# A change to a kernel

A Trainium2 kernel in raw Bass. Each change is traced through the code before it is run; then its result is given, and at the end why.

## The inputs

The reference program's inputs, by name, type and shape:

~~~text
L0_attn_x: float32 [2, 2048, 512]
L0_attn_Wq: float32 [512, 2048]
L0_attn_Wk: float32 [512, 2048]
L0_attn_Wv: float32 [512, 2048]
L0_attn_Wa: float32 [512, 16]
L0_attn_ba: float32 [16]
L0_attn_Wb: float32 [512, 16]
L0_attn_bb: float32 [16]
L0_attn_Wg: float32 [512, 2048]
L0_attn_Wo: float32 [2048, 512]
L0_attn_qcw: float32 [2048, 4]
L0_attn_qcb: float32 [2048]
L0_attn_kcw: float32 [2048, 4]
L0_attn_kcb: float32 [2048]
L0_attn_vcw: float32 [2048, 4]
L0_attn_vcb: float32 [2048]
L0_attn_ln_w: float32 [128]
L0_attn_ln_b: float32 [128]
L0_ffn_topk_idx: int32 [2, 256, 4]
L0_ffn_topk_weight: float32 [2, 256, 4]
L0_ffn_gate_weight: float32 [16, 352, 512]
L0_ffn_up_weight: float32 [16, 352, 512]
L0_ffn_down_weight: float32 [16, 512, 352]
~~~

## The kernel

This version passes the check below. Parts that the changes do not touch are left out, as marked.

~~~python
from contextlib import ExitStack
import concourse.bass as bass
import concourse.mybir as mybir
F32 = mybir.dt.float32
F32R = mybir.dt.float32r
I32 = mybir.dt.int32
ALU = mybir.AluOpType
ACT = mybir.ActivationFunctionType
P = 128
B, T, HID = 2, 2048, 512
H, D = 16, 128
KS = 4
NT = B * T
KC = HID // P
C = 128
G = 4
GT = G * C
GROUPS = T // GT
NG = NT // GT
NH = B * H
E, I, TOPK = 16, 352, 4
# ... lines 22 to 25 left out
TB = 32
# ... lines 27 to 52 left out
def wait(eng, sem, value):
    if isinstance(value, int) and value <= 0:
        return
    eng.wait_ge(sem, value)
# ... lines 57 to 62 left out
def program(nc, x, Wq, Wk, Wv, Wab, bab, Wg, Wo, taps, ln_w, ln_b, topk_idx, topk_weight, gate_up, down, out):
    with ExitStack() as ctx:
# ... lines 65 to 78 left out
        bank = [ctx.enter_context(nc.psum_tensor(f"bank{i}", [P, 512], F32)) for i in range(8)]
# ... lines 80 to 83 left out
def prepare(nc, bank, ident, pow_half, moe, inputs, xT_d, gates_d):
    x_rows, Wab, bab, topk_idx, topk_weight, gate_up, down = inputs
    xT_hi_d, xT_lo_d = xT_d
    DOWN, PREP = (bank[4], bank[5], bank[2], bank[3]), bank[6:8]
    NM = len(IC)
    TT = GT // P
    with ExitStack() as ctx:
# ... lines 91 to 126 left out
        scale = sb("scale", [H, G, C])
# ... lines 128 to 168 left out
        def _(sp):
# ... lines 170 to 182 left out
            def store(g):
                hi, lo = parts(g)
                wait(sp, hi_done, g * TT + TT)
                sp.dma_start(xT_hi_d[bass.ds(g, 1)].rearrange("o p k t -> (o p) k t"), hi[:].bitcast(F32))\
# ... lines 187 to 189 left out
                sp.dma_start(xT_lo_d[bass.ds(g, 1)].rearrange("o p k t -> (o p) k t"), lo[:].bitcast(F32))\
# ... lines 191 to 198 left out
                sp.dma_start(gates_d[3][bass.ds(g, 1)].rearrange("o h t -> (o h) t"), scale[:].rearrange("h c t -> h (c t)"))\
# ... lines 200 to 219 left out
        def _(pool):
# ... lines 221 to 236 left out
            def low(g, tiles):
                hi, lo = parts(g)
                for i in tiles:
                    cols = slice(i * P, (i + 1) * P)
# ... lines 241 to 243 left out
                    pool.tensor_tensor(lo[:, :, cols], xT[:, :, cols], hi[:, :, cols].bitcast(F32),
                                       ALU.subtract).then_inc(lo_done, 1)
            deviation(0)
            low(0, range(TT))
            cut_low(0, 0)
            def turn(j, group=True):
                for q in range(2):
# ... lines 251 to 259 left out
                    if group and q == 1:
                        low(j, range(TT))
# ... lines 262 to 265 left out
        def _(dve):
# ... lines 267 to 288 left out
            def gammas(g):
# ... lines 290 to 295 left out
                dve.tensor_scalar(scale[:], gam[:, :, 0:C], -S_K, None, ALU.mult).then_inc(scale_done, 1)
# ... lines 297 to 345 left out
        def _(act):
            def cut_high(e, q):
                wait(act, gu_loaded, 16 * e + 16)
                act.activation(gu_hi[:, q], gu_raw[:], ACT.Copy).then_inc(gu_hi_done, 1)
                wait(act, dn_loaded, 32 * e + 32)
                act.activation(dn_hi[:, q], dn_raw[:], ACT.Copy).then_inc(dn_hi_done, 1)
            def take(g, tiles):
                for i in tiles:
# ... lines 354 to 357 left out
                    cols = slice(i * P, (i + 1) * P)
                    tile = PREP[i % 2][:, :].rearrange("p (k n) -> p k n", k=KC)
                    wait(act, turned, g * TT + i + 1)
                    act.activation(xT[:, :, cols], tile, ACT.Copy)
                    act.activation(parts(g)[0][:, :, cols], tile, ACT.Copy).then_inc(hi_done, 1)
# ... lines 363 to 370 left out
            def turn(j, group=True):
                for q in range(2):
                    e = 2 * j + q
                    for m in range(NM):
# ... lines 375 to 380 left out
                        act.activation(h_hi[0:n, m], h[0:n, m], ACT.Copy).then_inc(h_hi_done, 1)
# ... lines 382 to 390 left out
        def _(pe):
# ... lines 392 to 410 left out
            def turn(j, group=True):
                for q in range(2):
# ... lines 413 to 415 left out
                    for m in range(NM):
# ... lines 417 to 420 left out
                        for u in range(2):
                            dst = bank[2 * (m % 2) + u][0:n, :]
                            cols = slice(u * I + i0, u * I + i0 + n)
                            for k in range(KC):
                                pe.matmul(dst, gu_hi[:, q, k, cols], x_hi[:, k], start=(k == 0), stop=False)
                                pe.matmul(dst, gu_hi[:, q, k, cols], x_lo[:, k], start=False, stop=False)
                                last = pe.matmul(dst, gu_lo[:, q, k, cols], x_hi[:, k], start=False,
# ... lines 428 to 434 left out
                    for m in range(NM):
# ... lines 436 to 440 left out
                        for t in range(TT):
                            dst, rows = DOWN[t][:], slice(t * P, (t + 1) * P)
                            pe.matmul(dst, h_hi[0:n, m, rows], dn_hi[0:n, q, m], start=(m == 0), stop=False)
                            pe.matmul(dst, h_hi[0:n, m, rows], dn_lo[0:n, q, m], start=False, stop=False)
                            last = pe.matmul(dst, h_lo[0:n, m, rows], dn_hi[0:n, q, m], start=False,
# ... lines 446 to 453 left out
def heads(nc, bank, ident, pow_half, xT_hi_d, xT_lo_d, gates_d, oT_d, weights, taps, ln_w, ln_b):
    NPROJ = len(weights)
    alpha_d, beta_d, gamma_d, scale_d = gates_d
    with ExitStack() as ctx:
# ... lines 458 to 462 left out
        same_c = sb("same_c", [P, TB])
        mask_c = sb("mask_c", [P, len(LEVELS), TB])
# ... lines 465 to 482 left out
        scale = sb("scale_c", [P, 2, G])
# ... lines 484 to 487 left out
        LT = sb("LT", [P, GROUPS, G, C])
        diag = sb("diag", [P, G, TB])
# ... lines 490 to 494 left out
        TTb = sb("TTb", [P, 2, G, TB])
        Tnb = sb("Tnb", [P, 2, G, TB])
        Yb = sb("Yb", [P, G, TB])
        Tn64 = sb("Tn64", [2 * TB, G, 2 * TB])
        MT = sb("MT", [P, G, 2 * TB])
        TT = sb("TT", [P, 2, G, C])
# ... lines 501 to 503 left out
        S = sb("S", [P, D])
# ... lines 505 to 514 left out
        PJ, WL, WH, TR, CO = bank[0:3], bank[3], bank[4], bank[5], bank[6:8]
# ... lines 516 to 524 left out
        scale_loaded = [sem(f"scale_loaded{i}") for i in range(2)]
        o_stored = sem("o_stored")
        proj_done = sem("proj_done")
        a_done = sem("a_done")
        step_done = sem("step_done")
        late_done = sem("late_done")
        l_done = sem("l_done")
        spread_done = sem("spread_done")
        chain_done = sem("chain_done")
        k_turned = sem("k_turned")
        v_turned = sem("v_turned")
        o_turned = sem("o_turned")
        carried = sem("carried")
        silu_done = sem("silu_done")
        tanh_done = sem("tanh_done")
        lb_done = sem("lb_done")
        mt32_done = sem("mt32_done")
        tt64_done = sem("tt64_done")
        mt64_done = sem("mt64_done")
        tt128_done = sem("tt128_done")
        tap_done = sem("tap_done")
        gate_done = sem("gate_done")
        w_done = sem("w_done")
        v_done = sem("v_done")
        oT_done = sem("oT_done")
        whi_done = sem("whi_done")
        wlo_done = sem("wlo_done")
        tap_copied = sem("tap_copied")
        decay_done = sem("decay_done")
        sel_built = sem("sel_built")
        lt_done = sem("lt_done")
        diag_done = sem("diag_done")
        lc_done = sem("lc_done")
        lx_done = sem("lx_done")
        at_done = sem("at_done")
        yb_done = sem("yb_done")
        tt_done = sem("tt_done")
        tn_done = sem("tn_done")
        tn64_done = sem("tn64_done")
        k_done = sem("k_done")
        r_done = sem("r_done")
        s_done = sem("s_done")
        conv_done = sem("conv_done")
        stats_done = sem("hstats_done")
        mv_done = sem("hmv_done")
        veps_done = sem("hveps_done")
        o_copied = sem("o_copied")
        on_done = sem("on_done")
        solve_done = sem("solve_done")
        t8_done = sem("t8_done")
        placed = sem("placed")
        tn_placed = sem("tn_placed")
        diag_b_done = sem("diag_b_done")
        q_gamma_done = sem("q_gamma_done")
        rstd_done = sem("hrstd_done")
        oG_done = sem("oG_done")
        block = ctx.enter_context(nc.Block())
        def turns(eng, turn):
            turn(eng, -1, 1, False, False, False, True, False)
            turn(eng, -1, 2, False, False, True, True, False)
            turn(eng, -1, 3, False, True, True, True, False)
            for g in range(GROUPS):
                turn(eng, 0, g, True, True, True, True, g > 0)
            with nc.Fori(1, NH - 1, engines=bass.OrderedEngineSet([eng.engine]), hint_back_edge=True) as hh:
                for g in range(GROUPS):
                    turn(eng, hh, g, True, True, True, True, True)
            for g in range(GROUPS):
                turn(eng, NH - 1, g, True, g < 3, g < 2, g < 1, True)
            turn(eng, NH, 0, False, False, False, False, True)
        def counter(hh, g):
            def at(per, d, c=0):
                return hh * (GROUPS * per) + ((g + d) * per + c)
            return at
        def chunk(c):
# ... lines 599 to 604 stand in the diff
            return (hh * (GROUPS // 2)) * 16 + (g // 2 + 1) * 16
        @block.sync
        def _(sp):
            def load_x(b, g):
                group = b * GROUPS + g
                sp.dma_start(x_hi[:, :, g * GT:(g + 1) * GT].bitcast(F32), xT_hi_d[group]).then_inc(x_loaded[g], 16)
                sp.dma_start(x_lo[:, :, g * GT:(g + 1) * GT].bitcast(F32), xT_lo_d[group]).then_inc(x_loaded[g], 16)
            def load_w(i, h):
                sp.dma_start(w_raw[:, i], weights[i][:, bass.ds(h * D, D)].rearrange("(k p) n -> p k n", p=P))\
                  .then_inc(w_loaded[i], 16)
            def load_tap(h):
                sp.dma_start(tap_next[:], taps[bass.ds(h, 1)].rearrange("o p (i j) -> (o p) i j", i=3))\
                  .then_inc(tap_loaded, 16)
            batch = [0]
            def gate_row(src, hh, g):
                b = hh // H if isinstance(hh, int) else batch[0]
                return src.rearrange("g h t -> (g h) t")[bass.ds(hh + (b * (GROUPS - 1) + g) * H, 1)]
            def load_alpha(hh, g):
                q = g % 2
                sp.dma_start(alpha[:, q], gate_row(alpha_d, hh, g).to_broadcast([P, GT])).then_inc(alpha_loaded[q], 16)
            def load_beta(hh, g):
                q = g % 2
                sp.dma_start(beta[:, q], gate_row(beta_d, hh, g).rearrange("o (c p) -> p (o c)", p=P),
                             allow_slow_non_contiguous=True).then_inc(beta_loaded[q], 16)
            def load_gamma(hh, g):
                q = g % 2
                sp.dma_start(gamma[:, q].rearrange("p c t -> p (c t)"),
                             gate_row(gamma_d, hh, g).to_broadcast([P, G * (1 + C)])).then_inc(gamma_loaded[q], 16)
            def load_scale(hh, g):
                q = g % 2
                sp.dma_start(scale[:, q], gate_row(scale_d, hh, g).rearrange("o (c p) -> p (o c)", p=P),
                             allow_slow_non_contiguous=True).then_inc(scale_loaded[q], 16)
            def turn(hh, g, x_next=None, after_next=True):
                at = counter(hh, g)
                after = (hh, g + 1) if g < 3 else (hh + 1, 0)
                later = (hh + 1, g + 1) if g < 3 else (hh + 2, 0)
                if not (isinstance(hh, int) and after[0] >= NH):
                    wait(sp, s_done, at(4, 0, 1))
                    load_gamma(*after)
                    wait(sp, r_done, at(4, 0))
                    load_scale(*after)
                if not (isinstance(hh, int) and later[0] >= NH):
                    sp.wait_ge(diag_b_done, at(1, 4))
                    load_beta(*later)
                    sp.wait_ge(decay_done, at(1, 4))
                    load_alpha(*later)
                if not (isinstance(hh, int) and hh == 0 and g == 0):
                    sp.wait_ge(oG_done, at(1, 0))
                    where, gw = (hh, g - 1) if g > 0 else (hh - 1, 3)
                    sp.dma_start(oT_d[bass.ds(where, 1), :, gw * GT:(gw + 1) * GT].rearrange("o p t -> (o p) t"), oG[:])\
                      .then_inc(o_stored, 16)
                if g == 2 and after_next:
                    h2 = (hh + 2) & (H - 1)
                    h2 = fixed(sp, h2, H - 1)
                    for i in range(NPROJ):
                        sp.wait_ge(wlo_done, hh * NPROJ + (NPROJ + i + 1))
                        load_w(i, h2)
                    sp.wait_ge(tap_copied, hh + 2)
                    load_tap(h2)
                if x_next is not None:
                    sp.wait_ge(proj_done, NPROJ * ((H - 1) * GROUPS + x_next + 1))
                    load_x(1, x_next)
            sp.dma_start(lnw[:], ln_w).then_inc(ln_loaded, 16)
            sp.dma_start(lnb[:], ln_b).then_inc(ln_loaded, 16)
            load_w(0, 0)
            load_x(0, 0)
            load_tap(0)
            for i in range(1, NPROJ):
                load_w(i, 0)
            for g in range(2):
                load_beta(0, g)
                load_alpha(0, g)
            load_gamma(0, 0)
            load_scale(0, 0)
# ... lines 679 to 718 left out
        def _(pool):
            n = 0
            full = [oT[:, l * P:(l + 1) * P] for l in range(len(LEVELS))]
            for tile in (none[:], TT[:], Tn64[:], oT[:], decay[:, :, :, 0:1]):
# ... lines 723 to 753 left out
            def turn(pool, hh, g, chain, late, inv, proj, ln):
                at = counter(hh, g)
                par, cur = (g + 1) % 2, g % 2
                for s in range(STEPS):
# ... lines 758 to 772 left out
                    if inv and s == T8P_AT:
# ... lines 774 to 776 left out
                        pool.tensor_tensor(TTb[:, cur].rearrange("p c (q t) -> p c q t", t=SB),
                                           Tc[:].rearrange("p c (o t) -> p c o t", o=1).to_broadcast([P, G, TB // SB, SB]),
                                           same_c[:].rearrange("p (c q t) -> p c q t", c=1, t=SB)
                                           .to_broadcast([P, G, TB // SB, SB]), ALU.mult).then_inc(t8_done, 1)
# ... lines 781 to 783 left out
                    if late and s == QG_AT:
                        pool.wait_ge(silu_done, at(3, 1, 2))
                        pool.wait_ge(gamma_loaded[par], row_loads(hh, g + 1))
                        wait(pool, chain_done, at(12, 0))
                        pool.tensor_tensor(q_gamma[:, par].rearrange("p (c t) -> p c t", c=G),
                                           qT[:, par].rearrange("p (c t) -> p c t", c=G),
                                           gamma[:, par, :, 1:1 + C], ALU.mult).then_inc(q_gamma_done, 1)
# ... lines 791 to 800 left out
        def _(dve):
# ... lines 802 to 808 left out
            dve.tensor_reduce(same_c[:], same[:].rearrange("p (q t) -> p t q", t=TB), mybir.AxisListType.X, ALU.add)\
               .then_inc(compact_built, 1)
            for l in range(len(LEVELS)):
                dve.tensor_reduce(mask_c[:, l], oT[:, l * P:(l + 1) * P].rearrange("p (q t) -> p t q", t=TB),
                                  mybir.AxisListType.X, ALU.add).then_inc(compact_built, 1)
            dve.wait_ge(compact_built, 1 + len(LEVELS))
            def turn(dve, hh, g, chain, late, inv, proj, ln):
                at = counter(hh, g)
                par, cur = (g + 1) % 2, g % 2
                for s in range(STEPS):
                    if late and s == AT_AT:
                        dve.wait_ge(a_done, at(1, 2))
                        dve.wait_ge(decay_done, at(1, 2))
                        wait(dve, chain_done, at(12, 0))
                        dve.tensor_tensor(AT[:, par], WL[:].rearrange("p (c t) -> p c t", c=G),
                                          decay[:, par, :, 1:1 + C], ALU.mult).then_inc(at_done, 1)
                    if g == 1 and s == 0 and proj and has_next(hh):
                        dve.wait_ge(tap_loaded, (hh + 2) * 16)
                        dve.wait_ge(silu_done, at(3, 3))
                        dve.tensor_copy(tap[:], tap_next[:]).then_inc(tap_copied, 1)
                    if ln and s == BN_AT:
                        dve.wait_ge(o_copied, at(4, 0))
                        wait(dve, on_done, at(4, -1))
                        for c in range(G):
                            dve.bn_stats(stats[:, c], o[:, (g - 1) % 2, c]).then_inc(stats_done, 1)
                    if ln and s == K_AT:
                        dve.wait_ge(stats_done, at(4, 0))
                    if late and s == K_AT:
                        dve.wait_ge(k_turned, at(1, 2))
                        dve.tensor_tensor(k_rows[:, par], TR[:].rearrange("p (c d) -> p c d", c=G),
                                          decay[:, par, :, C:C + 1].to_broadcast([P, G, D]), ALU.mult).then_inc(k_done, 1)
                    if chain and s in CHAIN:
                        k = CHAIN[s]
                        c, r = k // 3, k % 3
                        if r == 0:
                            dve.wait_ge(chain_done, at(12, 0, k + 1))
                            if c == 0:
                                dve.wait_ge(v_done, at(1, 1))
                                dve.wait_ge(scale_loaded[cur], row_loads(hh, g))
                            dve.scalar_tensor_tensor(out=R[:], in0=CO[c % 2][:, 0:D], scalar=scale[:, cur, c:c + 1],
                                                     in1=v_rows[:, cur, c], op0=ALU.mult, op1=ALU.add).then_inc(r_done, 1)
                        if r == 2:
                            dve.wait_ge(chain_done, at(12, 0, k + 1))
                            dve.wait_ge(s_done, at(4, 0, c + 1))
                            if g == 3 and c == 3:
                                dve.memset(S[:], 0.0).then_inc(s_done, 1)
                            else:
                                dve.scalar_tensor_tensor(out=S[:], in0=S[:], scalar=gamma[:, cur, c, C:C + 1],
                                                         in1=CO[c % 2][:, 2 * D:3 * D], op0=ALU.mult, op1=ALU.add)\
                                   .then_inc(s_done, 1)
                    if inv and s == T8_AT:
                        dve.wait_ge(t8_done, at(1, 3))
                        wait(dve, late_done, at(LATE_PER, 1))
                        dve.transpose(Tnb[:, cur], TTb[:, cur]).then_inc(tn_done, 1)
                    if inv and s in YB_AT:
                        l = YB_AT[s]
                        dve.wait_ge(step_done, at(4, 2, 2 * l + 1))
                        dve.tensor_tensor(Yb[:], WL[:, 0:G * TB].rearrange("p (c t) -> p c t", c=G),
                                          mask_c[:, l].rearrange("p (c t) -> p c t", c=1).to_broadcast([P, G, TB]),
                                          ALU.mult).then_inc(yb_done, 1)
                    if inv and s in TT_AT:
                        l = TT_AT[s]
                        dve.wait_ge(step_done, at(4, 2, 2 * l + 2))
                        dve.tensor_tensor(TTb[:, cur], TTb[:, cur], WL[:, 0:G * TB].rearrange("p (c t) -> p c t", c=G),
                                          ALU.subtract).then_inc(tt_done, 1)
                        dve.wait_ge(tt_done, at(2, 2, l + 1))
                        dve.transpose(Tnb[:, cur], TTb[:, cur]).then_inc(tn_done, 1)
                    if ln and s == AGGR_AT:
                        for c in range(G):
                            dve.bn_aggr(mv[:, c], stats[:, c]).then_inc(mv_done, 1)
                        dve.wait_ge(mv_done, at(4, 0))
                        dve.tensor_scalar(veps[:], mv[:, :, 1], EPS, None, ALU.add).then_inc(veps_done, 1)
                    if ln and s == ON_AT:
                        dve.wait_ge(rstd_done, at(1, 0))
                        wait(dve, o_turned, at(1, -1))
                        for c in range(G):
                            dve.tensor_scalar(on[:, c], o[:, (g - 1) % 2, c], mv[:, c, 0:1], rstd[:, c:c + 1],
                                              ALU.subtract, ALU.mult).then_inc(on_done, 1)
                    if late and s == TN64_AT:
                        dve.wait_ge(tt64_done, at(2, 1, 1))
                        wait(dve, late_done, at(LATE_PER, 1))
                        dve.transpose(Tn64[TB:2 * TB, :, 0:TB], TT[0:TB, par, :, TB:2 * TB]).then_inc(tn64_done, 1)
                    if proj and s in CONV_AT:
                        i, j = CONV_AT[s]
                        if j == 0:
                            dve.wait_ge(tap_done, at(3, 3, i + 1))
                        else:
                            dve.wait_ge(conv_done, at(9, 3, 3 * i + j))
                        to = slice(KS - 2 - j, KS - 2 - j + GT)
                        dve.scalar_tensor_tensor(out=conv[i][:, to], in0=PJ[PJ_OF[(g + 3) % 4][i]][:],
                                                 scalar=tap[:, i, j + 1:j + 2], in1=conv[i][:, to],
                                                 op0=ALU.mult, op1=ALU.add).then_inc(conv_done, 1)
                    if proj and s == DECAY_AT:
                        dve.wait_ge(alpha_loaded[par], row_loads(hh, g + 3))
                        dve.wait_ge(diag_b_done, at(1, 4))
                        wait(dve, k_done, at(1, 2))
                        wait(dve, at_done, at(1, 2))
                        for c in range(G):
                            last = dve.tensor_tensor_scan(decay[:, par, c, 1:1 + C], alpha[:, par, chunk(c)], diag_b[:, c],
                                                          0.0, ALU.mult, ALU.add)
                        last.then_inc(decay_done, 1)
                    if proj and s == LT_AT:
                        dve.wait_ge(l_done, at(1, 4))
                        dve.wait_ge(decay_done, at(1, 4))
                        wait(dve, late_done, at(LATE_PER, 0))
                        dve.scalar_tensor_tensor(out=LT[:, (g + 3) % 4], in0=TR[:].rearrange("p (c t) -> p c t", c=G),
                                                 scalar=S_K * S_K, in1=decay[:, par, :, 0:C], op0=ALU.mult, op1=ALU.mult)\
                           .then_inc(lt_done, 1)
                    if proj and s == DIAG_AT:
                        dve.wait_ge(lt_done, at(1, 4))
                        wait(dve, lc_done, at(1, 3))
                        for q in range(P // TB):
                            dve.tensor_tensor(diag[quad(q)], LT[quad(q), (g + 3) % 4, :, quad(q)],
                                              same_c[quad(q)].rearrange("p (c t) -> p c t", c=1).to_broadcast([TB, G, TB]),
                                              ALU.mult).then_inc(diag_done, 1)
                        dve.wait_ge(diag_done, at(4, 4))
                        wait(dve, lx_done, at(1, 3))
                        dve.tensor_reduce(Lc[:], diag[:].rearrange("p c (q t) -> p c t q", t=SB), mybir.AxisListType.X,
                                          ALU.add).then_inc(lc_done, 1)
                    if proj and s == LX_AT:
                        dve.wait_ge(lc_done, at(1, 4))
                        wait(dve, spread_done, at(1, 3))
                        dve.tensor_tensor(Lx[:], Lc[:].rearrange("p c (t o) -> p c t o", o=1).to_broadcast([P, G, SB, SB]),
                                          sel[:].rearrange("p c (o i) -> p c o i", o=1).to_broadcast([P, G, SB, SB]),
                                          ALU.mult).then_inc(lx_done, 1)
            turns(dve, turn)
        @block.scalar
        def _(act):
            act.wait_ge(built, BUILT)
            act.wait_ge(compact_built, 1 + len(LEVELS))
            act.wait_ge(ln_loaded, 32)
            def cut_high(i, loads):
                act.wait_ge(w_loaded[i], loads)
                act.activation(w_hi[:, i], w_raw[:, i], ACT.Copy).then_inc(whi_done, 1)
            for i in range(NPROJ):
                cut_high(i, 16)
# ... lines 945 to 951 stand in the diff
                        wait(act, v_turned, at(1, 1))
                        act.activation(vT[:, cur], conv[2][:, 0:GT], ACT.Silu, bias=tap[:, 2, KS:KS + 1])\
                           .then_inc(silu_done, 1)
                        act.wait_ge(proj_done, at(NPROJ, 3))
                        wait(act, oG_done, at(1, -1))
                        act.activation(gT[:, (g + 2) % 4], PJ[PJ_OF[(g + 2) % 4][3]][:], ACT.Tanh, scale=0.5)\
                           .then_inc(tanh_done, 1)
                    if s == GATE_AT and inv:
                        act.wait_ge(tanh_done, at(1, 3))
                        act.activation(gT[:, (g + 2) % 4], gT[:, (g + 2) % 4], ACT.Copy, scale=0.5, bias=0.5)\
                           .then_inc(gate_done, 1)
                    if proj and s == DIAGB_AT:
                        act.wait_ge(beta_loaded[par], row_loads(hh, g + 3))
                        wait(act, decay_done, at(1, 3))
                        for c in range(G):
                            last = act.activation(diag_b[:, c], ident[:, 0], ACT.Copy, scale=beta[:, par, c:c + 1])
                        last.then_inc(diag_b_done, 1)
                    if late and s in PLACE_AT:
                        act.wait_ge(tt_done, at(2, 2))
                        wait(act, chain_done, at(12, 0))
                        for q in PLACE_AT[s]:
                            act.activation(TT[quad(q), par, :, quad(q)], TTb[quad(q), par], ACT.Copy).then_inc(placed, 1)
                    if late and s == TN_PLACE_AT:
                        act.wait_ge(tn_done, at(3, 2))
                        wait(act, late_done, at(LATE_PER, 1))
                        for q in (0, 1):
                            act.activation(Tn64[quad(q), :, quad(q)], Tnb[quad(q), par], ACT.Copy).then_inc(tn_placed, 1)
                    if late and s in LATE_COPY:
                        k = LATE_COPY[s]
# ... lines 981 to 996 stand in the diff
                        act.activation(Wc[:], CO[k // 3 % 2][:, D:2 * D], ACT.Copy, scale=S_K).then_inc(w_done, 1)
                    if s in O_AT and (chain if O_AT[s] < 3 else ln):
                        c, back = O_AT[s], 1 if O_AT[s] == 3 else 0
                        act.wait_ge(s_done, at(4, -back, c + 2))
                        if c == 0:
                            wait(act, on_done, at(4, -1))
                        act.activation(o[:, (g - back) % 2, c], CO[c % 2][:, 3 * D:], ACT.Copy).then_inc(o_copied, 1)
                    if proj and s == LB_AT:
                        act.wait_ge(spread_done, at(1, 4))
                        wait(act, t8_done, at(1, 3))
                        act.activation(Lb[:].rearrange("p c t i -> p (c t i)"), TR[:, 0:G * SB * SB], ACT.Copy)\
                           .then_inc(lb_done, 1)
                    if proj and s in TAP_AT:
                        i = TAP_AT[s]
                        ahead = (g + 3) % 4
                        act.wait_ge(proj_done, at(NPROJ, 3, i + 1))
                        if i == 0:
                            act.wait_ge(tap_copied, (hh + 1) + (1 if g >= 1 else 0))
                        wait(act, silu_done, at(3, 2, i + 1))
                        wait(act, conv_done, at(9, 2, 3 * i + 3))
                        before = none[:] if ahead == 0 else conv[i][:, GT:GT + KS - 1]
                        act.activation(conv[i][:, 0:KS - 1], before, ACT.Copy).then_inc(carried, 1)
                        act.wait_ge(carried, at(3, 3, i + 1))
                        act.activation(conv[i][:, KS - 1:], PJ[PJ_OF[ahead][i]][:], ACT.Copy, scale=tap[:, i, 0:1])\
                           .then_inc(tap_done, 1)
                    if late and s == VROWS_AT:
                        act.wait_ge(v_turned, at(1, 2))
                        wait(act, r_done, at(4, 0))
                        act.activation(v_rows[:, par], TR[:].rearrange("p (c d) -> p c d", c=G), ACT.Copy)\
                           .then_inc(v_done, 1)
                    if proj and s == KSILU_AT:
                        act.wait_ge(conv_done, at(9, 3, 3))
                        wait(act, chain_done, at(12, 0))
                        act.activation(kT[:, (g + 3) % 4], conv[0][:, 0:GT], ACT.Silu, bias=tap[:, 0, KS:KS + 1])\
                           .then_inc(silu_done, 1)
                    if proj and s == QSILU_AT:
                        act.wait_ge(conv_done, at(9, 3, 6))
                        wait(act, q_gamma_done, at(1, 2))
                        wait(act, a_done, at(1, 2))
                        act.activation(qT[:, par], conv[1][:, 0:GT], ACT.Silu, bias=tap[:, 1, KS:KS + 1])\
                           .then_inc(silu_done, 1)
                    if ln and s == OT_AT:
                        act.wait_ge(o_turned, at(1, 0))
                        wait(act, oG_done, at(1, -1))
                        act.activation(oT[:], TR[:], ACT.Identity, bias=lnb[:, 0:1], scale=lnw[:, 0:1])\
                           .then_inc(oT_done, 1)
                    if proj and (g, s) in CUT_AT and has_next(hh):
                        i = CUT_AT[g, s]
                        act.wait_ge(proj_done, hh * (GROUPS * NPROJ) + (3 * NPROJ + i + 1))
                        cut_high(i, (hh + 2) * 16)
            turns(act, turn)
        @block.tensor
        def _(pe):
            def turn(pe, hh, g, chain, late, inv, proj, ln):
                at = counter(hh, g)
                par, cur = (g + 1) % 2, g % 2
                ahead = (g + 3) % 4
                sent = [0]
                def bank_waits(i):
                    back, user = PJ_FREED[ahead][i]
                    if user == 3:
                        wait(pe, tanh_done, at(1, 4 - back))
                    else:
                        wait(pe, conv_done, at(9, 3 - back, 3 * user + 3))
                def project_some(n):
                    cols = slice(ahead * GT, ahead * GT + GT)
                    for _ in range(n):
                        i, j = divmod(sent[0], 3 * KC)
                        k, part = divmod(j, 3)
                        sent[0] += 1
                        dst = PJ[PJ_OF[ahead][i]][:]
                        if j == 0:
                            bank_waits(i)
                            if i == 0:
                                pe.wait_ge(x_loaded[ahead], (((hh + (1 if g >= 1 else 0)) >> 4) + 1) * 32)
                            pe.wait_ge(wlo_done, (hh + (1 if g >= 1 else 0)) * NPROJ + (i + 1))
                        a, b = ((w_hi, x_hi), (w_hi, x_lo), (w_lo, x_hi))[part]
                        last = pe.matmul(dst, a[:, i, k], b[:, k, cols], start=(j == 0), stop=(j == 3 * KC - 1))
                        if j == 3 * KC - 1:
                            last.then_inc(proj_done, 1)
                def visit_waits(v):
                    if inv and v in (0, 2):
                        pe.wait_ge(tn_done, at(3, 2, v // 2 + 1))
                        if v == 0 and late:
                            pe.wait_ge(at_done, at(1, 2))
                    if inv and v in (1, 3):
# ... lines 1083 to 1097 stand in the diff
                        for c in range(G):
                            for q in range(P // TB):
                                w = WL[quad(q), c * TB:(c + 1) * TB]
                                if v in (0, 2):
                                    last = pe.matmul(w, LT[quad(q), (g + 2) % 4, c, quad(q)], Tnb[quad(q), cur, c],
                                                     start=True, stop=True)
                                else:
                                    last = pe.matmul(w, Yb[quad(q), c], TTb[quad(q), cur, c], start=True, stop=True)
                        last.then_inc(step_done, 1)
# ... lines 1107 to 1126 stand in the diff
                    c, r = divmod(k, 3)
                    w = CO[c % 2]
                    if r == 0:
                        pe.wait_ge(s_done, at(4, 0, c + 1))
                        wait(pe, o_copied, at(4, 0, c - 1))
                        pe.matmul(w[:, 0:D], kT[:, g, chunk(c)], S[:], start=True, stop=True)\
                          .then_inc(chain_done, 1)
# ... lines 1134 to 1140 stand in the diff
                        if c == 0:
                            pe.wait_ge(k_done, at(1, 1))
                            pe.wait_ge(at_done, at(1, 1))
                            pe.wait_ge(q_gamma_done, at(1, 1))
                        pe.matmul(w[:, 3 * D:], q_gamma[:, cur, chunk(c)], S[:], start=True, stop=False)
                        pe.matmul(w[:, 3 * D:], AT[:, cur, c], Wc[:], start=False, stop=True)
                        pe.matmul(w[:, 2 * D:3 * D], k_rows[:, cur, c], Wc[:], start=True, stop=True)\
                          .then_inc(chain_done, 1)
                for s in range(STEPS):
                    if late and s == A_AT:
                        pe.wait_ge(silu_done, at(3, 1, 2))
                        pe.wait_ge(tt_done, at(2, 2))
                        for c in range(G):
                            last = pe.matmul(WL[:, chunk(c)], kT[:, (g + 1) % 4, chunk(c)], qT[:, par, chunk(c)],
                                             start=True, stop=True)
                        last.then_inc(a_done, 1)
                    if s in VISIT_AT:
                        visit_waits(VISIT_AT[s])
                    if proj:
                        project_some(1)
                    if s in VISIT_AT:
                        visit(VISIT_AT[s])
                    if proj:
                        project_some(PIECES[s] - 1)
                    if chain and s in CHAIN:
                        chain_step(CHAIN[s])
                    if late and s == KT_AT:
                        if inv:
                            pe.wait_ge(lb_done, at(1, 3))
                        for c in range(G):
                            last = pe.transpose(TR[:, chunk(c)], kT[:, (g + 1) % 4, chunk(c)], ident[:, 0])
                        last.then_inc(k_turned, 1)
                    if late and s == VT_AT:
                        pe.wait_ge(silu_done, at(3, 2))
                        pe.wait_ge(k_done, at(1, 2))
                        for c in range(G):
                            last = pe.transpose(TR[:, chunk(c)], vT[:, par, chunk(c)], ident[:, 0])
                        last.then_inc(v_turned, 1)
                    if ln and s == ON_TURN_AT:
                        pe.wait_ge(on_done, at(4, 0))
                        if late:
                            pe.wait_ge(v_done, at(1, 2))
                        for c in range(G):
                            last = pe.transpose(TR[:, chunk(c)], on[:, c], ident[:, 0])
                        last.then_inc(o_turned, 1)
                    if proj and s == L_AT:
                        pe.wait_ge(silu_done, at(3, 3, 1))
                        if ln:
                            pe.wait_ge(oT_done, at(1, 0))
                        elif late:
                            pe.wait_ge(v_done, at(1, 2))
                        elif inv:
                            pe.wait_ge(lb_done, at(1, 3))
                        for c in range(G):
                            k = kT[:, ahead, chunk(c)]
                            last = pe.matmul(TR[:, chunk(c)], k, k, start=True, stop=True)
                        last.then_inc(l_done, 1)
                    if proj and s == BASE_AT:
                        pe.wait_ge(lx_done, at(1, 4))
                        pe.matmul(TR[:, 0:G * SB * SB], same[:], Lx[:].rearrange("p c t i -> p (c t i)"),
                                  start=True, stop=True).then_inc(spread_done, 1)
            turns(pe, turn)
def project(nc, bank, moe, x_rows, oT_d, Wo, out_rows):
    HQ = 4
    with ExitStack() as ctx:
        def sb(name, shape, dt=F32):
            return ctx.enter_context(nc.sbuf_tensor(name, shape, dt))
        def sem(name):
            return ctx.enter_context(nc.semaphore(name))
        wo_raw = sb("wo_raw", [P, H, HID])
        wo_hi = sb("wo_hi", [P, H, HID], F32R)
        wo_lo = sb("wo_lo", [P, H, HID], F32R)
        o_raw = sb("o_raw", [P, 2, H, P])
        o_hi = sb("o_hi", [P, 2, H, P], F32R)
# ... lines 1215 to 1264 left out
        def _(act):
            wait(act, o_loaded[0], 16)
            act.activation(o_hi[:, 0], o_raw[:, 0], ACT.Copy).then_inc(o_hi_done, 1)
            for i in range(0, H, HQ):
                act.wait_ge(wo_loaded[i // HQ], 16)
                act.activation(wo_hi[:, i:i + HQ], wo_raw[:, i:i + HQ], ACT.Copy).then_inc(wo_hi_done, 1)
            def turn(j, skip=0):
                for q in range(skip, 2):
                    wait(act, o_loaded[q], 16 * j + 16)
                    wait(act, tile_done, 2 * j + q - 1)
                    act.activation(o_hi[:, q], o_raw[:, q], ACT.Copy).then_inc(o_hi_done, 1)
# ... lines 1276 to 1353 left out
~~~

## The check

Each version is built for the chip and then run in the instruction-level simulator with its race detector on. The run must end, and the outputs must be finite and agree with the reference within bounds. A version can fail by a data race, a semaphore race, a deadlock, NaN or inf, wrong values, a read of memory that it has not written, or a refusal by the build. The simulator fills memory that was never written with NaN and refuses most reads of bytes that still belong to an earlier tile.

## Change 1, to the kernel above

~~~diff
--- before.py
+++ after.py
@@ -599,6 +599,8 @@
             return slice(c * C, (c + 1) * C)
         def quad(q):
             return slice(q * TB, (q + 1) * TB)
+        def half(c):
+            return c // 2
         def has_next(hh):
             return not isinstance(hh, int) or 0 <= hh < NH - 1
         def row_loads(hh, g):
@@ -945,7 +947,7 @@
             def turn(act, hh, g, chain, late, inv, proj, ln):
                 at = counter(hh, g)
                 par, cur = (g + 1) % 2, g % 2
-                wh = WH[:, 0:GT // 2].rearrange("p (c t) -> p c t", c=G)
+                wh = WH[:, 0:GT // 4].rearrange("p (c t) -> p c t", c=G // 2)
                 for s in range(STEPS):
                     if s == VSILU_AT and inv:
                         act.wait_ge(conv_done, at(9, 3))
@@ -981,16 +983,23 @@
                         act.wait_ge(late_done, at(LATE_PER, 1, k + 1))
                         if k == 0:
                             for u in (1, 3):
-                                act.activation(MT[quad(u), :, 0:TB], wh[quad(u), :, 0:TB], ACT.Copy).then_inc(mt32_done, 1)
+                                for odd in range(2):
+                                    act.activation(MT[quad(u), odd::2, 0:TB], wh[quad(u - odd), :, 0:TB], ACT.Copy)\
+                                       .then_inc(mt32_done, 1)
                         if k == 1:
                             for u in (0, 2):
-                                act.activation(TT[quad(u), par, :, quad(u + 1)], wh[quad(u), :, 0:TB], ACT.Copy, scale=-1.0)\
-                                   .then_inc(tt64_done, 1)
+                                for odd in range(2):
+                                    act.activation(TT[quad(u), par, odd::2, quad(u + 1)], wh[quad(u + odd), :, 0:TB], ACT.Copy,
+                                                   scale=-1.0).then_inc(tt64_done, 1)
                         if k == 2:
-                            act.activation(MT[64:128], wh[64:128], ACT.Copy).then_inc(mt64_done, 1)
+                            for odd in range(2):
+                                rows = slice(0, 64) if odd else slice(64, 128)
+                                act.activation(MT[64:128, odd::2], wh[rows], ACT.Copy).then_inc(mt64_done, 1)
                         if k == 3:
-                            act.activation(TT[0:64, par, :, 64:128], wh[0:64], ACT.Copy, scale=-1.0)\
-                               .then_inc(tt128_done, 1)
+                            for odd in range(2):
+                                rows = slice(64, 128) if odd else slice(0, 64)
+                                act.activation(TT[0:64, par, odd::2, 64:128], wh[rows], ACT.Copy, scale=-1.0)\
+                                   .then_inc(tt128_done, 1)
                     if chain and s in CHAIN and CHAIN[s] % 3 == 1:
                         k = CHAIN[s]
                         act.wait_ge(chain_done, at(12, 0, k + 1))
@@ -1083,15 +1092,15 @@
                         pe.wait_ge(yb_done, at(2, 2, v // 2 + 1))
                     if late and v == 0:
                         pe.wait_ge(tn_done, at(3, 2))
-                        wait(pe, tt128_done, at(1, 1))
+                        wait(pe, tt128_done, at(2, 1))
                     if late and v == 1:
-                        pe.wait_ge(mt32_done, at(2, 2))
+                        pe.wait_ge(mt32_done, at(4, 2))
                     if late and v == 2:
-                        pe.wait_ge(tt64_done, at(2, 2))
+                        pe.wait_ge(tt64_done, at(4, 2))
                         pe.wait_ge(tn64_done, at(1, 2))
                         pe.wait_ge(tn_placed, at(2, 2))
                     if late and v == 3:
-                        pe.wait_ge(mt64_done, at(1, 2))
+                        pe.wait_ge(mt64_done, at(2, 2))
                         pe.wait_ge(placed, at(4, 2))
                 def visit(v):
                     if inv:
@@ -1107,20 +1116,22 @@
                     if late:
                         for c in range(G):
                             if v in (0, 1):
-                                cols = slice(c * 64, c * 64 + TB)
+                                cols = slice(half(c) * 64, half(c) * 64 + TB)
                                 for u in (0, 2):
                                     lo, hi = quad(u), quad(u + 1)
                                     if v == 0:
-                                        last = pe.matmul(WH[hi, cols], LT[lo, (g + 1) % 4, c, hi], Tnb[lo, par, c],
+                                        last = pe.matmul(WH[lo if c % 2 else hi, cols], LT[lo, (g + 1) % 4, c, hi],
+                                                         Tnb[lo, par, c], start=True, stop=True)
+                                    else:
+                                        last = pe.matmul(WH[hi if c % 2 else lo, cols], MT[hi, c, 0:TB], TTb[hi, par, c],
                                                          start=True, stop=True)
-                                    else:
-                                        last = pe.matmul(WH[lo, cols], MT[hi, c, 0:TB], TTb[hi, par, c],
-                                                         start=True, stop=True)
+                            cols = slice(half(c) * 64, half(c) * 64 + 64)
+                            low, high = slice(0, 64), slice(64, 128)
                             if v == 2:
-                                last = pe.matmul(WH[64:128, c * 64:c * 64 + 64], LT[0:64, (g + 1) % 4, c, 64:128], Tn64[:, c],
+                                last = pe.matmul(WH[low if c % 2 else high, cols], LT[low, (g + 1) % 4, c, high], Tn64[:, c],
                                                  start=True, stop=True)
                             if v == 3:
-                                last = pe.matmul(WH[0:64, c * 64:c * 64 + 64], MT[64:128, c], TT[64:128, par, c, 64:128],
+                                last = pe.matmul(WH[high if c % 2 else low, cols], MT[high, c], TT[high, par, c, high],
                                                  start=True, stop=True)
                         last.then_inc(late_done, 1)
                 def chain_step(k):
@@ -1134,7 +1145,7 @@
                     if r == 1:
                         pe.wait_ge(r_done, at(4, 0, c + 1))
                         if c == 0:
-                            pe.wait_ge(tt128_done, at(1, 1))
+                            pe.wait_ge(tt128_done, at(2, 1))
                         pe.matmul(w[:, D:2 * D], TT[:, cur, c], R[:], start=True, stop=True).then_inc(chain_done, 1)
                     if r == 2:
                         pe.wait_ge(w_done, at(4, 0, c + 1))
~~~

### Trace

**Step 1. The diff, hunk by hunk.**
- 599: adds `half(c)`, giving 0,0,1,1 for c = 0..3.
- 947: `wh` in `heads`' ScalarE turn becomes `WH[:, 0:128]` seen as two slots of 64, on bank[4]; it was four slots of 64.
- 983: the four late copies are split by `odd`. They read `wh`, write `MT` and `TT`, and increment `mt32_done`, `tt64_done`, `mt64_done` and `tt128_done` twice as often.
- 1092: PE waits in `visit_waits` on those four semaphores get larger counts.
- 1116: late matmuls place odd chunks on the opposite partitions of WH, with columns from `half(c)`.
- 1145: the chain's wait on `tt128_done` is scaled.

**Step 2. `half` and the view.** 128 columns split as c=2, t=64. Chunks 0 and 1 use columns 0:64, chunks 2 and 3 use 64:128. `odd::2` selects chunks 0,2 or 1,3, and slot j holds chunk 2j+odd. The shapes match: `MT[quad(u), odd::2, 0:TB]` is [32,2,32] against `wh[...]` [32,2,32], and k=2 is [64,2,64] on both sides. `C`, `G` and `GT` are module constants, so every name is defined.

**Step 3. Do producer and reader agree on partitions?**
- v=0: an even chunk lands at `hi`, quads 1 and 3, and an odd chunk at `lo`, quads 0 and 2. The k=0 copy reads `wh[quad(u - odd)]` for u=1,3: quads 1,3 for even and 0,2 for odd.
- v=1: even at `lo`, odd at `hi`. The copy reads `quad(u + odd)` for u=0,2, which gives 0,2 and 1,3.
- v=2: even in 64:128, odd in 0:64; the copy uses `slice(0, 64) if odd`.
- v=3: even in 0:64, odd in 64:128; the copy uses `slice(64, 128) if odd`.

All four agree, so the values are routed correctly if they are read in time.

**Step 4. Can two row tiles write one bank and quadrant together?** The Trainium skill's PSUM page says that different row tiles may not access one bank at the same time, and measured the error within one bank × quadrant. In v=0, quads 0 and 1 are both written from row tile `lo`=0, and quads 2 and 3 from row tile 2. In v=1 the rows are quad 1 for quads 0,1 and quad 3 for quads 2,3. v=2 uses rows 0:64 only, v=3 rows 64:128 only. No quadrant has two row tiles within a visit. Between visits, v=1 waits for `mt32_done`, v=2 for `tt64_done` and v=3 for `mt64_done`, each raised by a ScalarE copy that waited for `late_done`. That separates them. Every matmul is a group of its own with `start=True, stop=True`, so clearing bits in the quadrant harms no partial sum.

**Step 5. PE counts.** The first late turn is `turn(eng, -1, 3, False, True, ...)`, so hh=-1, g=3.
- `mt32_done` at(4, 2) = -16 + 5·4 = 4, and the k=0 copies make 2·2 = 4.
- `tt64_done` at(4, 2) = 4, again four copies.
- `mt64_done` at(2, 2) = -8 + 10 = 2, two copies.
- `tt128_done` at(2, 1) = -8 + 8 = 0, skipped by `wait`, as it should be on the first visit.
- The chain at hh=0, g=0: at(2, 1) = 0 + 2 = 2, both copies of the first late turn.

A middle turn, hh=1, g=0: `tt64_done` at(4, 2) = 16 + 8 = 24. Late turns up to it number 1 + 4 + 1 = 6, and 6·4 = 24. All PE waits follow the doubling, and none exceeds what is produced.

**Step 6. Are there other waiters on the four semaphores?** The VectorE turn, which the diff does not touch, holds:
`dve.wait_ge(tt64_done, at(2, 1, 1))`
`wait(dve, late_done, at(LATE_PER, 1))`
`dve.transpose(Tn64[TB:2 * TB, :, 0:TB], TT[0:TB, par, :, TB:2 * TB])`

Before the change, `tt64_done` rose by 2 a turn, and the first increment of a turn was the u=0 copy, covering quad 0 for all chunks. The wait at(2, 1, 1) named exactly that copy: at hh=-1, g=3 it is -8 + 8 + 1 = 1.

Now the u=0 work is two copies, giving counts 1 (even) and 2 (odd). The threshold is still 1. The transpose reads all four chunks, while only chunks 0 and 2 are promised. The write of `TT[quad(0), par, 1::2, quad(1)]` is not covered.

At hh=0, g=0 the wait is 0 + 2 + 1 = 3, but the previous late turn already left the semaphore at 4. It passes at once and covers neither copy. At hh=1, g=0 it is 8 + 2 + 1 = 11 against 20 left before that turn. At the last late turn, hh=15, g=2, it is 120 + 6 + 1 = 127 against 4·(1 + 60 + 2) = 252. The gap grows with every turn.

**Step 7. Does another wait order the transpose after the copies?** `late_done` at(LATE_PER, 1) names the previous turn's visits, since the ScalarE copy of this turn waits for at(LATE_PER, 1, k + 1). It says nothing of this turn's k=1 copy. PE's v=2 waits for `tt64_done` at(4, 2) and also for `tn64_done` at(1, 2), so what follows v=2 comes after the transpose and cannot order it. Other VectorE waits, such as `tap_done` or `o_copied`, name ScalarE work of unrelated stages. The step constants (`TN64_AT`, `LATE_COPY`, `TAP_AT`, `CONV_AT`) are left out, so accidental order through one of those cannot be fully excluded; it would have to hold in turns with `late` but no `proj` as well, such as hh=15, g=2, where the tap and conv path is absent. No printed wait states the dependency. The engines run independently, so a ScalarE write of `TT` and a VectorE read of the same bytes remain unordered.

**Step 8. Remaining places.** ScalarE reading quad 0 and writing quad 1: it is a one-input copy, the starts are multiples of 32, and the spans are 32 or 64. The two-input quadrant rule concerns VectorE only. The Trainium skill does not say that ScalarE's input and output must share a start. `MT` overwrites: k=2 rewrites `MT[64:128]` after `late_done` k+1=3, hence after v=1's reads. `TT` names are unchanged. The Pool fill loop includes `TT[:]`, so a too-early first read would probably find initialised bytes rather than NaN; later ones would find an earlier group's block, which is finite but stale.

**Step 9. Weighing.** One fault: the unscaled `dve.wait_ge(tt64_done, at(2, 1, 1))`, which on the first late turn guards half the data and afterwards none. It cannot block, as its target is too low. A stale `Tn64` could also give wrong values, but the race detector should meet the unordered pair, ScalarE's write of `TT[0:32, par, ..., 32:64]` and VectorE's transpose, first. The forecast is a data race.

Verdict before the run: it fails with a data race (chance of passing: 4 in 100).

### Result

The version failed with a data race.

~~~text
RaceCondition: Single-core race (core 0)
READ(TT) without proper synchronization with prior op WRITE(TT) which is Activation instruction #5909, but this READ is only synchronized with Activation instructions through #5908.
Prior Instruction I-5573 : ACT Activation wait:S[late_done]>=506 out=[dt.float32@TT_set+32:[[1024, 32], [256, 2], [1, 32]]] in=[dt.float32@bank4_set:[[512, 32], [64, 2], [1, 32]], 0, -1, 0] func=ActivationFunctionType.Copy  update:S[tt64_done]++1
Current Instruction I-4202 : DVE StreamTranspose wait:S[late_done]>=504 out=[dt.float32@Tn64_set+8192:[[256, 32], [64, 4], [1, 32]]] in=[dt.float32@TT_set+32:[[1024, 32], [128, 4], [1, 32]]]  update:S[tn64_done]++1
~~~

## Trying a fix

Step 6 found this fault. The message fits `hh` = 31, `g` = 1: `late_done` 504 and 506 belong to the read and the write. VectorE's `tt64_done` target there is 253, against 504 already counted. A repair must count both `u` = 0 copies: 506.

~~~diff
--- before.py
+++ after.py
@@ -888,5 +888,5 @@
                                               ALU.subtract, ALU.mult).then_inc(on_done, 1)
                     if late and s == TN64_AT:
-                        dve.wait_ge(tt64_done, at(2, 1, 1))
+                        dve.wait_ge(tt64_done, at(4, 1, 2))
                         wait(dve, late_done, at(LATE_PER, 1))
                         dve.transpose(Tn64[TB:2 * TB, :, 0:TB], TT[0:TB, par, :, TB:2 * TB]).then_inc(tn64_done, 1)
~~~

In the first late turn the target is 2, and the first two of its four copies are the even and odd halves of `u` = 0, all that the transpose reads. These copies need only visit 1, which does not need the transpose, so no wait cycle appears. The printed waits on the other three semaphores are scaled. What remains is a hidden waiter or a second fault masked by this race; both seem unlikely. Chance of passing: 93 in 100.

The patched version passed the check.

The run confirms that this one wait cured the race in the simulator; the patched version was not run on a chip. No order beyond the data is added, and the split stays whole. The message prints the 504 and 506 of `late_done`; placing them at `hh` = 31, `g` = 1 rests on the left-out `LATE_PER` being 4, which is inferred. The try's claim that no wait cycle appears also rests on left-out step constants: visits 0 and 1, both counted by the copies' wait, need VectorE results such as `yb_done`, whose place before the transpose is not printed. In the first late turn the old target already needed the first `u` = 0 copy, and the new one adds only the copy that ScalarE issues next. No other printed place needs mending.

## Why change 1 failed

Where nothing else orders the reader, a partial count is good only while it covers all the writes that the reader uses. Before the change, the first of two copies a turn, u=0, wrote all four chunks, so `at(2, 1, 1)` was right. The rule comes from the code's counts.

A chip could be harmed too: the Trainium skill's architecture page says engines run in parallel, ordered only by semaphores, and calls unsynchronised access a real hazard. The transpose could take stale `TT` (not run).

The trace in hindsight. Step 6 decided it, with the unscaled wait. It is false in "At the last late turn, hh=15, g=2, it is 120 + 6 + 1 = 127 against 4·(1 + 60 + 2) = 252": NH is 32, so that turn is hh=31, g=2, with 248 + 6 + 1 = 255 against 4·(1 + 124 + 2) = 508. Step 7 is false in "such as hh=15, g=2, where the tap and conv path is absent": hh=15 runs inside the Fori with `proj` True; among late turns of the last head the path is absent at hh=31, g=1 and g=2.

Step 7's doubt about accidental order rested on left-out constants. The result settles it for hh=31, g=1, the first late turn without `proj`, if LATE_PER is 4; likely the projection waits covered earlier turns. The patched version's single edit bears out steps 3 to 5 for the simulator only.

To carry over. When an instruction is split so that a semaphore rises more often per turn, rescale every wait on it on every engine, including ones the change leaves alone, and recount which copies each partial count names.
